# A change to a kernel

A Trainium2 kernel in raw Bass for eight cores. Each change is traced through the code before it is run; then its result is given, and at the end why.

## The inputs

From the reference program:

~~~python
kernel_name = 'mk_prb_d1_jaxref_1024_a4d800'
def setup_inputs(seed: int = 0):
    np.random.seed(seed)
    _w = jnp.asarray
    def _L0_attn_setup():
        import jax, jax.numpy as jnp
        import numpy as np
        B, S, H = (2, 8192, 1024)
        NUM_HEADS = 16
        HEAD_DIM = H // NUM_HEADS
        KERNEL = 7
        DILATION = 1
        SCALE = 1.0 / np.sqrt(HEAD_DIM)
        key = jax.random.key(seed)
        ks = jax.random.split(key, 9)
        init = 0.02
        return {'hidden_states': jax.random.normal(ks[0], (B, S, H), dtype=jnp.float32), 'w_q': jax.random.normal(ks[1], (H, H), dtype=jnp.float32) * init, 'b_q': jnp.zeros((H,), dtype=jnp.float32), 'w_k': jax.random.normal(ks[2], (H, H), dtype=jnp.float32) * init, 'b_k': jnp.zeros((H,), dtype=jnp.float32), 'w_v': jax.random.normal(ks[3], (H, H), dtype=jnp.float32) * init, 'b_v': jnp.zeros((H,), dtype=jnp.float32), 'w_o': jax.random.normal(ks[4], (H, H), dtype=jnp.float32) * init, 'b_o': jnp.zeros((H,), dtype=jnp.float32)}
    _L0_attn_in = _L0_attn_setup()
    def _L0_ffn_setup():
        import jax, jax.numpy as jnp
        import numpy as np
        EPS = 1e-05
        @jax.custom_vjp
        def ste_quantize(w):
            scale = jnp.maximum(jnp.mean(jnp.abs(w)), EPS)
            return jnp.clip(jnp.round(w / scale), -1.0, 1.0)
        def _ste_fwd(w):
            return (ste_quantize(w), None)
        def _ste_bwd(_, g):
            return (g,)
        ste_quantize.defvjp(_ste_fwd, _ste_bwd)
        key = jax.random.key(seed)
        k1, k2 = jax.random.split(key)
        x = jax.random.normal(k1, (8, 8192, 1024), dtype=jnp.float32)
        weight = jax.random.normal(k2, (1024, 1024), dtype=jnp.float32) * 0.02
        return {'x': x, 'weight': weight}
    _L0_ffn_in = _L0_ffn_setup()
    _d = {
        "L0_attn_hidden_states": _L0_attn_in["hidden_states"],
        "L0_attn_w_q": _L0_attn_in["w_q"],
        "L0_attn_b_q": _L0_attn_in["b_q"],
        "L0_attn_w_k": _L0_attn_in["w_k"],
        "L0_attn_b_k": _L0_attn_in["b_k"],
        "L0_attn_w_v": _L0_attn_in["w_v"],
        "L0_attn_b_v": _L0_attn_in["b_v"],
        "L0_attn_w_o": _L0_attn_in["w_o"],
        "L0_attn_b_o": _L0_attn_in["b_o"],
        "L0_ffn_weight": _L0_ffn_in["weight"],
    }
    _x0 = _d["L0_attn_hidden_states"]
    _d["L0_attn_hidden_states"] = jax.random.normal(jax.random.fold_in(jax.random.key(seed), 1), (2, 16384, 1024), dtype=_x0.dtype)
    del _x0
    return _d
~~~

## The kernel

This version passes the check below. Lines that stand in the diff are not repeated here, as marked.

~~~python
import contextlib
import ml_dtypes
import numpy as np
import concourse.bass as bass
import concourse.mybir as mybir
from concourse.bass_utils import run_bass_kernel_spmd
F32 = mybir.dt.float32
BF16 = mybir.dt.bfloat16
AF = mybir.ActivationFunctionType
ALU = mybir.AluOpType
AX = mybir.AxisListType
H = 1024
NH = 16
NC = 8
OWN = 4096
TQ = 122
KW = 128
# ... lines 18 to 29 stand in the diff
        self.count = {}
        self.point = {}
        self.seen = {e: {} for e in self.items}
    def do(self, eng, f, key=None):
        sem = None
        if key is not None:
            sem = eng
            self.count[sem] = self.count.get(sem, 0) + 1
            self.point[key] = (sem, self.count[sem])
        self.items[eng].append((f, sem, 1))
    def dma(self, eng, slot, f, key):
        self.count[slot] = self.count.get(slot, 0) + 16
        self.point[key] = (slot, self.count[slot])
        self.items[eng].append((f, slot, 16))
    def need(self, eng, *keys):
        for key in keys:
            sem, value = self.point[key]
            if self.seen[eng].get(sem, 0) < value:
                self.seen[eng][sem] = value
                self.items[eng].append((None, sem, value))
def build_program():
    nc = bass.Bass("TRN2", target_bir_lowering=False)
    x_h = nc.dram_tensor("x", [ROWS, H], F32, kind="ExternalInput").ap()
    w_h = {n: nc.dram_tensor(n, [H, H], F32, kind="ExternalInput").ap()
           for n in ("wq", "wk", "wv", "wo", "wft")}
    bias_h = nc.dram_tensor("bias", [128, 24], F32, kind="ExternalInput").ap()
    bo_h = nc.dram_tensor("bo", [128, H], F32, kind="ExternalInput").ap()
    id_h = nc.dram_tensor("idm", [128, 128], BF16, kind="ExternalInput").ap()
    mk_h = nc.dram_tensor("mk", [128, 3 * KW], F32, kind="ExternalInput").ap()
# ... lines 59 to 65 stand in the diff
        def sb(name, cols, dt):
            return st.enter_context(nc.sbuf_tensor(name, [128, cols], dt))
# ... lines 68 to 76 stand in the diff
        sm = [sb(f"sm{k}", 8 * KW, F32) for k in range(2)]
# ... lines 78 to 86 stand in the diff
        bias = sb("bias_sb", 24, F32)
        bq8 = sb("bq8", 8, F32)
        bvb = sb("bvb", 8 * 128, BF16)
        ones = sb("ones", 128, F32)
        cst = sb("cst", 4, F32)
        bst = [sb(f"bst{k}", 12, F32) for k in range(2)]
        mv = [sb(f"mv{k}", 4, F32) for k in range(2)]
        nmx = [sb(f"nmx{k}", 8, F32) for k in range(2)]
        den = [sb(f"den{k}", 8, F32) for k in range(2)]
        rec = [sb(f"rec{k}", 8, F32) for k in range(2)]
        wab = sb("wab", 16, F32)
        p_p, p_s, p_f = ps("p_p", 512 * NP), ps("p_s"), ps("p_f")
        p_a = ps("p_a", 512)
# ... lines 100 to 113 stand in the diff
                q.dma("gpsimd", f"{n}{half}", lambda e, k=k: e.dma_start(
                    w_b[n][:, 4 * k * H:(4 * k + 4) * H].rearrange("p (c n) -> p c n", c=4, n=H)[:, :, cols],
                    w_h[n][512 * k:512 * k + 512, cols].rearrange("(c p) n -> p c n", c=4, p=128)),
                    ("w", n, half))
        def constant_load():
            q.dma("sync", "cb", lambda e: e.dma_start(bias[:, :], bias_h[:, :]), "bias")
            q.dma("sync", "cm", lambda e: e.dma_start(mk[:, :], mk_h[:, :]), "mk")
        def consts():
            q.do("vector", lambda e: e.memset(ones[:, :], 1.0))
# ... lines 123 to 128 stand in the diff
            q.do("vector", lambda e: e.tensor_scalar_mul(bq8[:, :], bias[:, 0:8], 0.125), "bq8")
# ... lines 130 to 192 stand in the diff
            jobs[0] += 1
# ... lines 194 to 246 stand in the diff
                q.point[("v", i)] = q.point[("pj", n)]
            v_open[(i, jh)] = (n, bank)
        def v_evict(i, jh):
            n, bank = v_open.pop((i, jh))
            q.need("scalar", ("pj", n))
            if i >= 2:
                q.need("scalar", ("av", i - 2, 1))
            q.do("scalar", lambda e: e.copy(v_sb[i % 2][:, 512 * jh:512 * jh + 512], bank), ("pev", n))
# ... lines 255 to 262 stand in the diff
                for par in range(2):
# ... lines 264 to 272 stand in the diff
            return t[0:n, :].rearrange("p (h n) -> p h n", h=8, n=KW)
        def mask_max(i, hf):
            mt = 0 if i == 0 else (2 if i == NW - 1 else 1)
            q.need("vector", ("s", i, hf), "mk")
            if i >= 1:
                q.need("vector", ("en", i - 1, hf))
            q.do("vector", lambda e: e.tensor_tensor(
                heads(sm[hf]), heads(p_s),
                mk[0:TQ, KW * mt:KW * mt + KW][:, None, :].broadcast_to([TQ, 8, KW]),
                ALU.add), ("sadd", i, hf))
            q.need("vector", ("sadd", i, hf))
            if i >= 1:
                q.need("vector", ("exp", i - 1, hf))
            q.do("vector", lambda e: e.tensor_reduce(
                nmx[hf][0:TQ, :], heads(sm[hf]), AX.X, ALU.max, negate=True), ("nmx", i, hf))
        def exps(i, hf, of=range(8)):
            q.need("scalar", ("nmx", i, hf))
            if i >= 1:
                q.need("scalar", ("rec", i - 1, hf))
            for h in of:
                q.do("scalar", lambda e, h=h: e.activation(
                    sm[hf][0:TQ, KW * h:KW * h + KW], sm[hf][0:TQ, KW * h:KW * h + KW], AF.Exp,
                    bias=nmx[hf][0:TQ, h:h + 1], accum_out=den[hf][0:TQ, h:h + 1]),
                    ("exp", i, hf) if h == 7 else None)
        def weights(i, hf):
            q.need("vector", ("exp", i, hf))
            q.do("vector", lambda e: e.reciprocal(rec[hf][0:TQ, :], den[hf][0:TQ, :]), ("rec", i, hf))
            q.need("vector", ("rec", i, hf))
            if i >= 1:
                q.need("vector", ("et", i - 1, hf))
            else:
                q.need("vector", "en0")
            q.do("vector", lambda e: e.tensor_tensor(
                heads(en[hf]), heads(sm[hf]),
                rec[hf][0:TQ, :][:, :, None].broadcast_to([TQ, 8, KW]), ALU.mult), ("en", i, hf))
        def e_transpose(i, hf):
            q.need("sync", ("en", i, hf), ("av", i - 1, hf) if i >= 1 else ("ternk", 6))
            q.dma("sync", f"te{hf}", lambda e: e.dma_start_transpose(
                et[hf].rearrange("p (h n) -> p h n", h=8, n=KW), en[hf][:, :]), ("et", i, hf))
        def att_v(i, hf):
            q.need("tensor", ("et", i, hf), ("vsb", i, hf))
            if i >= 1 or hf:
                q.need("tensor", ("att", i, 0) if hf else ("att", i - 1, 1))
            for c in range(4):
                for par in range(2):
                    col, h = TQ * c, 4 * par + c
                    q.do("tensor", lambda e, c=4 * hf + c, par=par, col=col, h=h: e.matmul(
                        p_a[64 * par:64 * par + 64, col:col + TQ],
                        v_sb[i % 2][:, 128 * c + 64 * par:128 * c + 64 * par + 64],
# ... lines 322 to 377 stand in the diff
        def wf_abs(k, by):
            q.need(by, ("wf", k))
            if by == "vector":
                q.do("vector", lambda e: e.tensor_reduce(
                    wab[:, k:k + 1], wf32[k], AX.X, ALU.add, apply_absolute_value=True), ("wabs", k))
            else:
                q.do("scalar", lambda e: e.activation(
                    w_b["wft"][:, k * H:(k + 1) * H], wf32[k], AF.Abs, accum_out=wab[:, k:k + 1]),
                    ("wabs", k))
        def wf_scale():
            q.need("vector", *[("wabs", k) for k in range(8)])
            q.do("vector", lambda e: e.tensor_reduce(
                wab[:, 8:9], wab[:, 0:8], AX.X, ALU.add), "wsum")
            q.need("tensor", "wsum")
            q.do("tensor", lambda e: e.matmul(
                p_f[:, 0:1], ones[:, :], wab[:, 8:9], start=True, stop=True), "wtot")
            q.need("vector", "wtot")
            q.do("vector", lambda e: e.tensor_scalar(
                wab[:, 9:10], p_f[:, 0:1], 1.0 / (H * H), 1e-5, ALU.mult, ALU.max), "wscale")
            q.need("vector", "wscale")
# ... lines 398 to 413 stand in the diff
            q.need("tensor", ("w", "wo", jh), "bvb")
            for k in range(8):
                q.do("tensor", lambda e, k=k: e.matmul(
                    bank, bvb[:, 128 * k:128 * k + 128],
                    w_b["wo"][:, k * H + 512 * jh:k * H + 512 * jh + 512],
                    start=(k == 0), stop=(k == 7)), ("pj", n) if k == 7 else None)
            q.need("vector", ("pj", n), "bo")
            q.do("vector", lambda e: e.tensor_tensor(
                brow[:, 512 * jh:512 * jh + 512], bank, brow[:, 512 * jh:512 * jh + 512],
                ALU.add), ("pev", n))
            q.point["brow"] = q.point[("pev", n)]
# ... lines 425 to 469 stand in the diff
        weight_load("wv", 0)
# ... lines 471 to 530 stand in the diff
                    k_job(b + 1, c)
            if n < NW:
                scores(n, 0)
                mask_max(n, 0)
# ... lines 535 to 575 stand in the diff
                    e.wait_ge(sems[sem], n)
                elif sem is None:
                    f(e)
                else:
                    f(e).then_inc(sems[sem], n)
        @block.sync
        def _(e):
            run(e, q.items["sync"])
        @block.gpsimd
        def _(e):
            run(e, q.items["gpsimd"])
        @block.tensor
        def _(e):
            run(e, q.items["tensor"])
        @block.vector
        def _(e):
            run(e, q.items["vector"])
        @block.scalar
        def _(e):
            run(e, q.items["scalar"])
    return nc
def make_masks(core):
    t = np.arange(128)[:, None]
    j = np.arange(KW)[None, :]
    band = (j >= t) & (j <= t + 6)
    m = np.stack([band, band, band])
    half = NC // 2
    if core % half == 0:
        m[0][:, :3] = False
    if core % half == half - 1:
        m[2][:, OWN + 3 - TQ * (NW - 1):] = False
    add = np.where(m, np.float32(0.0), np.float32(NEG)).astype(np.float32)
    return np.ascontiguousarray(add.transpose(1, 0, 2).reshape(128, 3 * KW))
def kernel(L0_attn_hidden_states, L0_attn_w_q, L0_attn_b_q, L0_attn_w_k, L0_attn_b_k,
           L0_attn_w_v, L0_attn_b_v, L0_attn_w_o, L0_attn_b_o, L0_ffn_weight):
    x = np.ascontiguousarray(np.asarray(L0_attn_hidden_states, dtype=np.float32).reshape(-1, H))
    n_tok = x.shape[0]
    assert n_tok == NC * OWN
    xp = np.concatenate([np.zeros((3, H), np.float32), x,
                         np.zeros((ROWS - OWN - 3, H), np.float32)], axis=0)
    def vec(b):
        return np.asarray(b, np.float32).reshape(8, 128).T
    shared = {
        "wq": np.ascontiguousarray(L0_attn_w_q, dtype=np.float32),
        "wk": np.ascontiguousarray(L0_attn_w_k, dtype=np.float32),
        "wv": np.ascontiguousarray(L0_attn_w_v, dtype=np.float32),
        "wo": np.ascontiguousarray(L0_attn_w_o, dtype=np.float32),
        "wft": np.ascontiguousarray(np.asarray(L0_ffn_weight, np.float32).T),
        "bias": np.ascontiguousarray(np.concatenate(
            [vec(L0_attn_b_q), vec(L0_attn_b_k), vec(L0_attn_b_v)], axis=1)),
        "bo": np.ascontiguousarray(np.broadcast_to(
            np.asarray(L0_attn_b_o, np.float32).reshape(1, H), (128, H))),
    }
    nc = build_program()
    in_maps = []
    for c in range(NC):
        in_maps.append({**shared, "idm": np.eye(128).astype(ml_dtypes.bfloat16), "x": np.ascontiguousarray(xp[c * OWN:c * OWN + ROWS]),
                        "mk": make_masks(c)})
    res = run_bass_kernel_spmd(nc, in_maps, core_ids=list(range(NC)))
    out = np.concatenate([r["out"] for r in res.results], axis=0)
    return out.reshape(2, n_tok // 2, H).astype(np.float32)
~~~

## The check

Each version is built for the chip and then run in the instruction-level simulator with its race detector on. The run must end, and the outputs must be finite and agree with the reference within bounds. A version can fail by a data race, a semaphore race, a deadlock, NaN or inf, wrong values, a read of memory that it has not written, or a refusal by the build. The simulator fills memory that was never written with NaN and refuses most reads of bytes that still belong to an earlier tile.

## Change 1, to the kernel above

~~~diff
--- before.py
+++ after.py
@@ -18,12 +18,27 @@
 NW = 34
 BW = 4
 NB = (NW + BW - 1) // BW
-ROWS = TQ * (NW - 1) + KW + 3
+BQ = BW * TQ
+BK = BQ + KW - TQ
+NL = 33
+NO = OWN // KW
+RT = 5
+RC = RT * KW
+AR = 2 * KW
+ROWS = NL * KW
 NEG = -1.0e30
 def nwin(b):
     return min(BW, NW - BW * b)
 def own_rows(i):
     return min(TQ, OWN - TQ * i)
+def first_tile(b):
+    return BQ * b // KW
+def last_tile(b):
+    return (TQ * (BW * b + nwin(b)) + KW - TQ - 1) // KW
+def out_block(t):
+    return min(b for b in range(NB) if first_tile(b) <= t and t + 1 <= last_tile(b))
+def out_step(t):
+    return (KW * t + KW - 1) // TQ
 class Queues:
     def __init__(self):
         self.items = {e: [] for e in ("sync", "gpsimd", "tensor", "vector", "scalar")}
@@ -59,8 +74,9 @@
     out_h = nc.dram_tensor("out", [OWN, H], F32, kind="ExternalOutput").ap()
     q = Queues()
     NX, NR, NP = 3, 4, 3
-    slots = (["cm", "cb", "ci", "bo"] + [f"{n}{k}" for n in ("wq", "wk", "wv", "wo") for k in range(2)] + [f"x{k}" for k in range(NX)] + [f"r{k}" for k in range(NR)]
-             + [f"o{k}" for k in range(NR)] + [f"tx{k}" for k in range(2)] + [f"te{k}" for k in range(2)]
+    tile_of = {out_step(t): t for t in range(NO)}
+    slots = (["cm", "cb", "ci", "bo"] + [f"{n}{k}" for n in ("wq", "wk", "wv", "wo") for k in range(2)] + [f"x{k}" for k in range(5)] + [f"r{k}" for k in range(NR)]
+             + [f"o{k}" for k in range(NR)] + [f"t{k}{j}" for k in range(3) for j in range(RT)] + [f"te{k}" for k in range(2)]
              + [f"f{k}" for k in range(8)])
     with contextlib.ExitStack() as st:
         def sb(name, cols, dt):
@@ -68,9 +84,9 @@
         def ps(name, cols=1024, dt=F32):
             return st.enter_context(nc.psum_tensor(name, [128, cols], dt))
         w_b = {n: sb(n + "_b", 8 * H, BF16) for n in ("wq", "wk", "wv", "wo", "wft")}
-        xnt = [sb(f"xnt{k}", 8 * BW * KW, BF16) for k in range(3)]
-        qt = [sb(f"qt{k}", 8 * BW * TQ, BF16) for k in range(2)]
-        kt = [sb(f"kt{k}", 8 * BW * KW, BF16) for k in range(2)]
+        xnt = [sb(f"xnt{k}", 8 * RC, BF16) for k in range(3)]
+        qt = [sb(f"qt{k}", 8 * BQ + 8, BF16) for k in range(2)]
+        kt = [sb(f"kt{k}", 8 * BK, BF16) for k in range(2)]
         v_sb = [sb(f"v{k}", H, BF16) for k in range(2)]
         x_sb = [sb(f"x{k}", H, F32) for k in range(NX)]
         xn = [sb(f"xn{k}", H, BF16) for k in range(2)]
@@ -78,9 +94,8 @@
         en = [sb(f"en{k}", 8 * KW, BF16) for k in range(2)]
         et2 = sb("et", 2 * H, BF16)
         et = [et2[:, H * k:H * k + H] for k in range(2)]
-        wst = sb("wst", H, F32)
         idm = sb("idm_sb", 128, BF16)
-        att = [sb(f"att{k}", 8 * TQ, BF16) for k in range(2)]
+        att = sb("att", 8 * AR, BF16)
         xr = [sb(f"xr{k}", H, F32) for k in range(NR)]
         brow = sb("brow", H, F32)
         mk = sb("mk_sb", 3 * KW, F32)
@@ -100,14 +115,13 @@
         p_t = p_a[:, :].bitcast(BF16)
         wf32 = ([xr[k][:, :] for k in range(NR)]
                 + [xnt[2][:, 2 * H * k:2 * H * k + 2 * H].bitcast(F32) for k in range(2)]
-                + [et2[:, :].bitcast(F32), wst[:, :]])
+                + [et2[:, :].bitcast(F32), att[:, :].bitcast(F32)])
         sems = {n: st.enter_context(nc.semaphore("s_" + n))
                 for n in ["sync", "gpsimd", "tensor", "vector", "scalar"] + slots}
         block = st.enter_context(nc.Block())
-        def xw(b, c, w, lo, hi):
-            return xnt[b % 3][:, w * H + c * KW + lo:w * H + c * KW + hi]
-        def block_cols(b, k):
-            return xnt[b % 3][:, :].rearrange("p (w c n) -> p w c n", w=BW, c=8, n=KW)[:, :, k, :]
+        def rows_of(b, c, row, n):
+            lo = c * RC + row - KW * first_tile(b)
+            return xnt[b % 3][:, lo:lo + n]
         def weight_load(n, half):
             cols = slice(512 * half, 512 * half + 512)
             for k in range(2):
@@ -123,6 +137,8 @@
             q.do("vector", lambda e: e.memset(cst[:, 0:1], 1e-5))
             for k in range(2):
                 q.do("vector", lambda e, k=k: e.memset(en[k][:, :], 0.0), "en0")
+            for k in range(2):
+                q.do("vector", lambda e, k=k: e.memset(qt[k][:, 8 * BQ:8 * BQ + 8], 0.0), "qt0")
             q.do("vector", lambda e: e.memset(cst[:, 1:2], -0.5), "cst")
         def bias_forms():
             q.need("vector", "bias")
@@ -130,63 +146,69 @@
             q.do("vector", lambda e: e.tensor_copy(
                 bvb[:, :].rearrange("p (c n) -> p c n", c=8, n=128),
                 bias[:, 16:24][:, :, None].broadcast_to([128, 8, 128])), "bvb")
-        def x_load(i):
-            if i >= NX:
-                q.need("sync", ("xn", i - NX))
-            q.dma("sync", f"x{i % NX}", lambda e: e.dma_start(
-                x_sb[i % NX][:, :], x_h[TQ * i:TQ * i + KW, :]), ("x", i))
-        def layer_norm(i):
-            xs, bs, m = x_sb[i % NX], bst[i % 2], mv[i % 2]
-            q.need("vector", ("x", i), "cst")
+        def x_at(r):
+            return {3: sm[0], 4: sm[1]}.get(r, x_sb[r % NX])
+        def x_load(r):
+            if r >= 5:
+                q.need("sync", ("xn", {6: 0, 7: 1}.get(r, r - NX)))
+            q.dma("sync", f"x{r % 5}", lambda e: e.dma_start(
+                x_at(r)[:, :], x_h[KW * r:KW * r + KW, :]), ("x", r))
+        def stats(r):
+            xs, bs, m = x_at(r), bst[r % 2], mv[r % 2]
+            q.need("vector", ("x", r), "cst")
             for k in range(2):
                 q.do("vector", lambda e, k=k: e.bn_stats(
-                    bs[:, 6 * k:6 * k + 6], xs[:, 512 * k:512 * k + 512]), ("bst", i, k))
-            q.need("vector", ("bst", i, 1))
-            if i >= 2:
-                q.need("vector", ("xn", i - 2))
-            q.do("vector", lambda e: e.bn_aggr(m[:, 0:2], bs[:, 0:12]), ("mv", i))
-            q.need("scalar", ("mv", i))
+                    bs[:, 6 * k:6 * k + 6], xs[:, 512 * k:512 * k + 512]), ("bst", r, k))
+            q.need("vector", ("bst", r, 1))
+            if r >= 2:
+                q.need("vector", ("xn", r - 2))
+            q.do("vector", lambda e: e.bn_aggr(m[:, 0:2], bs[:, 0:12]), ("mv", r))
+        def rstd(r):
+            m = mv[r % 2]
+            q.need("scalar", ("mv", r))
             q.do("scalar", lambda e: e.activation(
-                m[:, 2:3], m[:, 1:2], AF.Ln, bias=cst[:, 0:1]), ("ln", i))
-            q.need("scalar", ("ln", i))
+                m[:, 2:3], m[:, 1:2], AF.Ln, bias=cst[:, 0:1]), ("ln", r))
+            q.need("scalar", ("ln", r))
             q.do("scalar", lambda e: e.activation(
-                m[:, 3:4], m[:, 2:3], AF.Exp, scale=cst[:, 1:2]), ("rstd", i))
-        def normalise(i):
-            b, w = divmod(i, BW)
-            xs, m, xo = x_sb[i % NX], mv[i % 2], xn[i % 2]
-            q.need("vector", ("rstd", i))
-            if i >= 2:
-                q.need("vector", ("txn" if i < 2 * BW + 2 else "xnt", i - 2))
-            if i in (2 * BW, 2 * BW + 1):
-                q.need("vector", "wft")
+                m[:, 3:4], m[:, 2:3], AF.Exp, scale=cst[:, 1:2]), ("rstd", r))
+        def normalise(r):
+            xs, m, xo = x_at(r), mv[r % 2], xn[r % 2]
+            q.need("vector", ("rstd", r))
+            if r >= 2:
+                q.need("vector", *xn_read[r - 2])
             q.do("vector", lambda e: e.tensor_scalar(
-                xo[:, :], xs[:, :], m[:, 0:1], m[:, 3:4], ALU.subtract, ALU.mult), ("xn", i))
-        def xnt_free(eng, i):
-            if 2 * BW <= i < 3 * BW:
-                q.need(eng, ("ternk", 4 + (i - 2 * BW) // 2))
-            if i >= 3 * BW:
-                q.need(eng, ("f", i - 3 * BW), ("v", i - 3 * BW), ("qk", i // BW - 3))
-        def xnt_to(i):
-            b, w = divmod(i, BW)
-            return xnt[b % 3][:, w * H:w * H + H].rearrange("p (c n) -> p c n", c=8, n=KW)
-        def xn_by_dma(i):
-            q.need("sync", ("xn", i))
-            xnt_free("sync", i)
-            q.dma("sync", f"tx{i % 2}", lambda e: e.dma_start_transpose(xnt_to(i), xn[i % 2][:, :]),
-                  ("xnt", i))
-        def xn_by_pe(i):
-            q.need("tensor", ("xn", i), "idm")
+                xo[:, :], xs[:, :], m[:, 0:1], m[:, 3:4], ALU.subtract, ALU.mult), ("xn", r))
+        xn_read = {r: [] for r in range(NL)}
+        def region_free(eng, b):
+            if b == 2:
+                q.need(eng, ("ternk", 4), ("ternk", 5))
+            if b >= 3:
+                t = max(t for t in range(NO) if out_block(t) == b - 3)
+                q.need(eng, ("f", t), ("v", BW * (b - 3) + BW - 1), ("qk", b - 3))
+        def region_at(b, r):
+            lo = KW * (r - first_tile(b))
+            return xnt[b % 3][:, :].rearrange("p (c n) -> p c n", c=8, n=RC)[:, :, lo:lo + KW]
+        def xn_by_dma(b, r):
+            q.need("sync", ("xn", r))
+            region_free("sync", b)
+            q.dma("sync", f"t{b % 3}{r - first_tile(b)}", lambda e: e.dma_start_transpose(region_at(b, r), xn[r % 2][:, :]),
+                  ("xnt", b, r))
+            xn_read[r].append(("xnt", b, r))
+        t_last = []
+        def xn_by_pe(r, *blocks):
+            q.need("tensor", ("xn", r), "idm")
             if t_last:
                 q.need("tensor", t_last[-1])
             for c in range(8):
                 q.do("tensor", lambda e, c=c: e.transpose(
-                    p_t[:, KW * c:KW * c + KW], xn[i % 2][:, 128 * c:128 * c + 128], idm[:, :]),
-                    ("txn", i) if c == 7 else None)
-            q.need("scalar", ("txn", i))
-            q.do("scalar", lambda e: e.copy(
-                xnt_to(i), p_t.rearrange("p (c n) -> p c n", c=8, n=KW)), ("xnt", i))
-            t_last.append(("xnt", i))
-        t_last = []
+                    p_t[:, KW * c:KW * c + KW], xn[r % 2][:, 128 * c:128 * c + 128], idm[:, :]),
+                    ("txn", r) if c == 7 else None)
+            xn_read[r].append(("txn", r))
+            for b in blocks:
+                q.need("scalar", ("txn", r))
+                q.do("scalar", lambda e, b=b: e.copy(
+                    region_at(b, r), p_t.rearrange("p (c n) -> p c n", c=8, n=KW)), ("xnt", b, r))
+                t_last.append(("xnt", b, r))
         jobs = [0]
         def next_bank():
             n = jobs[0]
@@ -194,53 +216,55 @@
             if n >= NP:
                 q.need("tensor", ("pev", n - NP))
             return n, p_p[:, 512 * (n % NP):512 * (n % NP) + 512]
+        def tiles_of(b):
+            return range(first_tile(b), last_tile(b) + 1)
         def q_job(b, c):
             n, bank = next_bank()
-            nw = nwin(b)
-            q.need("tensor", ("w", "wq", c // 4), *[("xnt", BW * b + w) for w in range(nw)])
+            m = TQ * nwin(b)
+            q.need("tensor", ("w", "wq", c // 4), *[("xnt", b, r) for r in tiles_of(b)])
             for k in range(8):
                 q.do("tensor", lambda e, k=k: e.matmul(
-                    bank[:, 0:TQ * nw],
+                    bank[:, 0:m],
                     w_b["wq"][:, k * H + 128 * c:k * H + 128 * c + 128],
-                    block_cols(b, k)[:, 0:nw, 3:3 + TQ],
+                    rows_of(b, k, BQ * b + 3, m),
                     start=(k == 0), stop=(k == 7)), ("pj", n) if k == 7 else None)
             q.need("scalar", ("pj", n), "bq8")
             if b >= 2:
                 q.need("scalar", ("s", BW * (b - 2) + BW - 1, 1))
             q.do("scalar", lambda e: e.activation(
-                qt[b % 2][:, c * BW * TQ:c * BW * TQ + TQ * nw], bank[:, 0:TQ * nw], AF.Identity,
+                qt[b % 2][:, c * BQ:c * BQ + m], bank[:, 0:m], AF.Identity,
                 bias=bq8[:, c:c + 1], scale=0.125), ("pev", n))
             q.point[("q", b, c)] = q.point[("pev", n)]
         def k_job(b, c, by="vector"):
             n, bank = next_bank()
-            nw = nwin(b)
-            q.need("tensor", ("w", "wk", c // 4), *[("xnt", BW * b + w) for w in range(nw)])
+            m = TQ * nwin(b) + KW - TQ
+            q.need("tensor", ("w", "wk", c // 4), *[("xnt", b, r) for r in tiles_of(b)])
             for k in range(8):
                 q.do("tensor", lambda e, k=k: e.matmul(
-                    bank[:, 0:KW * nw],
+                    bank[:, 0:m],
                     w_b["wk"][:, k * H + 128 * c:k * H + 128 * c + 128],
-                    block_cols(b, k)[:, 0:nw, :],
+                    rows_of(b, k, BQ * b, m),
                     start=(k == 0), stop=(k == 7)), ("pj", n) if k == 7 else None)
             q.point[("qk", b)] = q.point[("pj", n)]
             q.need(by, ("pj", n), "bias")
             if b >= 2:
                 q.need(by, ("s", BW * (b - 2) + BW - 1, 1))
-            to = kt[b % 2][:, c * BW * KW:c * BW * KW + KW * nw]
+            to = kt[b % 2][:, c * BK:c * BK + m]
             if by == "vector":
                 q.do("vector", lambda e: e.tensor_scalar(
-                    to, bank[:, 0:KW * nw], bias[:, 8 + c:9 + c], None, ALU.add), ("pev", n))
+                    to, bank[:, 0:m], bias[:, 8 + c:9 + c], None, ALU.add), ("pev", n))
             else:
                 q.do("scalar", lambda e: e.activation(
-                    to, bank[:, 0:KW * nw], AF.Identity, bias=bias[:, 8 + c:9 + c]), ("pev", n))
+                    to, bank[:, 0:m], AF.Identity, bias=bias[:, 8 + c:9 + c]), ("pev", n))
             q.point[("k", b, c)] = q.point[("pev", n)]
         v_open = {}
         def v_job(i, jh):
             b, w = divmod(i, BW)
             n, bank = next_bank()
-            q.need("tensor", ("w", "wv", jh), ("xnt", i))
+            q.need("tensor", ("w", "wv", jh), *[("xnt", b, r) for r in tiles_of(b)])
             for k in range(8):
                 q.do("tensor", lambda e, k=k: e.matmul(
-                    bank, xw(b, k, w, 0, KW),
+                    bank, rows_of(b, k, TQ * i, KW),
                     w_b["wv"][:, k * H + 512 * jh:k * H + 512 * jh + 512],
                     start=(k == 0), stop=(k == 7)), ("pj", n) if k == 7 else None)
             if jh == 1:
@@ -255,8 +279,9 @@
             q.point[("vsb", i, jh)] = q.point[("pev", n)]
         def scores(i, hf):
             b, w = divmod(i, BW)
+            q.need("tensor", "qt0")
             for c in range(4 * hf, 4 * hf + 4):
-                q.need("tensor", ("q", b, c), ("k", b, c))
+                q.need("tensor", ("q", b, min(c + 1, 7)), ("k", b, c))
             if i >= 1 or hf:
                 q.need("tensor", ("sadd", i, 0) if hf else ("sadd", i - 1, 1))
             for c in range(4 * hf, 4 * hf + 4):
@@ -264,9 +289,9 @@
                     col = 512 * par + KW * (c % 4)
                     rows = slice(64 * par, 64 * par + 64)
                     q.do("tensor", lambda e, c=c, col=col, rows=rows: e.matmul(
-                        p_s[0:TQ, col:col + KW],
-                        qt[b % 2][rows, c * BW * TQ + w * TQ:c * BW * TQ + w * TQ + TQ],
-                        kt[b % 2][rows, c * BW * KW + w * KW:c * BW * KW + w * KW + KW],
+                        p_s[:, col:col + KW],
+                        qt[b % 2][rows, c * BQ + w * TQ:c * BQ + w * TQ + KW],
+                        kt[b % 2][rows, c * BK + w * TQ:c * BK + w * TQ + KW],
                         start=True, stop=True),
                         ("s", i, hf) if (c % 4 == 3 and par == 1) else None)
         def heads(t, n=TQ):
@@ -322,56 +347,60 @@
                         et[hf][:, KW * h:KW * h + TQ],
                         start=True, stop=True), ("av", i, hf) if (c == 3 and par == 1) else None)
         def att_evict(i, hf):
+            n = own_rows(i)
             q.need("scalar", ("av", i, hf))
-            if i >= 2:
-                q.need("scalar", ("o", i - 2))
-            q.do("scalar", lambda e: e.copy(
-                att[i % 2][:, 4 * TQ * hf:4 * TQ * hf + 4 * TQ], p_a[:, 0:4 * TQ]), ("att", i, hf))
-        def f_proj(i):
-            b, w = divmod(i, BW)
-            q.need("tensor", "wft")
-            if i >= 1:
-                q.need("tensor", ("out", i - 1))
+            if i == 0:
+                q.need("scalar", ("ternk", 7))
+            if TQ * i + n > AR:
+                q.need("scalar", ("o", (TQ * i + n - 1 - AR) // KW))
+            done = 0
+            while done < n:
+                at = (TQ * i + done) % AR
+                m = min(n - done, AR - at)
+                q.do("scalar", lambda e, done=done, at=at, m=m: e.copy(
+                    att[:, :].rearrange("p (c n) -> p c n", c=8, n=AR)[:, 4 * hf:4 * hf + 4, at:at + m],
+                    p_a[:, 0:4 * TQ].rearrange("p (c n) -> p c n", c=4, n=TQ)[:, :, done:done + m]),
+                    ("att", i, hf))
+                done += m
+        def f_proj(t):
+            b = out_block(t)
+            q.need("tensor", "wft", *[("xnt", b, r) for r in (t, t + 1)])
+            if t >= 1:
+                q.need("tensor", ("out", t - 1))
             for k in range(8):
                 for jh in range(2):
                     q.do("tensor", lambda e, k=k, jh=jh: e.matmul(
-                        p_f[0:TQ, 512 * jh:512 * jh + 512], xw(b, k, w, 3, 3 + TQ),
+                        p_f[:, 512 * jh:512 * jh + 512], rows_of(b, k, KW * t + 3, KW),
                         w_b["wft"][:, k * H + 512 * jh:k * H + 512 * jh + 512],
-                        start=(k == 0), stop=False), ("f", i) if (k == 7 and jh == 1) else None)
-        def o_proj(i):
+                        start=(k == 0), stop=False), ("f", t) if (k == 7 and jh == 1) else None)
+        def o_proj(t):
+            i = out_step(t)
             q.need("tensor", ("w", "wo", 0), ("w", "wo", 1), ("att", i, 0))
             for k in range(8):
                 if k == 4:
                     q.need("tensor", ("att", i, 1))
+                lo = k * AR + KW * t % AR
                 for jh in range(2):
-                    q.do("tensor", lambda e, k=k, jh=jh: e.matmul(
-                        p_f[0:TQ, 512 * jh:512 * jh + 512], att[i % 2][:, k * TQ:k * TQ + TQ],
+                    q.do("tensor", lambda e, k=k, jh=jh, lo=lo: e.matmul(
+                        p_f[:, 512 * jh:512 * jh + 512], att[:, lo:lo + KW],
                         w_b["wo"][:, k * H + 512 * jh:k * H + 512 * jh + 512],
-                        start=False, stop=(k == 7)), ("o", i) if (k == 7 and jh == 1) else None)
-        def xr_load(i):
-            if i >= NR:
-                q.need("sync", ("st", i - NR))
-            else:
-                q.need("sync", ("ternk", i))
-            q.dma("sync", f"r{i % NR}", lambda e: e.dma_start(
-                xr[i % NR][:, :], x_h[3 + TQ * i:3 + TQ * i + KW, :]), ("xr", i))
-        def xr_bias(i):
-            n = own_rows(i)
-            q.need("gpsimd", ("xr", i), "brow")
+                        start=False, stop=(k == 7)), ("o", t) if (k == 7 and jh == 1) else None)
+        def xr_load(t):
+            q.need("sync", ("st", t - NR) if t >= NR else ("ternk", t))
+            q.dma("sync", f"r{t % NR}", lambda e: e.dma_start(
+                xr[t % NR][:, :], x_h[3 + KW * t:3 + KW * t + KW, :]), ("xr", t))
+        def xr_bias(t):
+            q.need("gpsimd", ("xr", t), "brow")
             q.do("gpsimd", lambda e: e.tensor_tensor(
-                xr[i % NR][0:n, :], xr[i % NR][0:n, :], brow[0:n, :], ALU.add), ("xrb", i))
-        def out_add(i):
-            n = own_rows(i)
-            q.need("vector", ("o", i), ("xrb", i))
+                xr[t % NR][:, :], xr[t % NR][:, :], brow[:, :], ALU.add), ("xrb", t))
+        def out_add(t):
+            q.need("vector", ("o", t), ("xrb", t))
             q.do("vector", lambda e: e.tensor_tensor(
-                xr[i % NR][0:n, :], p_f[0:n, :], xr[i % NR][0:n, :], ALU.add), ("out", i))
-        def store(i):
-            n = own_rows(i)
-            q.need("sync", ("out", i))
-            m = n // 16 * 16
-            for lo, hi in ((0, m), (m, n)):
-                q.dma("sync", f"o{i % NR}", lambda e, lo=lo, hi=hi: e.dma_start(
-                    out_h[TQ * i + lo:TQ * i + hi, :], xr[i % NR][lo:hi, :]), ("st", i))
+                xr[t % NR][:, :], p_f[:, :], xr[t % NR][:, :], ALU.add), ("out", t))
+        def store(t):
+            q.need("sync", ("out", t))
+            q.dma("sync", f"o{t % NR}", lambda e: e.dma_start(
+                out_h[KW * t:KW * t + KW, :], xr[t % NR][:, :]), ("st", t))
         def wf_load(k):
             q.dma("sync", f"f{k}", lambda e: e.dma_start(
                 wf32[k], w_h["wft"][128 * k:128 * k + 128, :]), ("wf", k))
@@ -398,16 +427,17 @@
             q.do("vector", lambda e: e.tensor_scalar_mul(wab[:, 10:11], wab[:, 9:10], 0.5))
             q.do("vector", lambda e: e.tensor_scalar_mul(wab[:, 11:12], wab[:, 9:10], -0.5), "wthr")
         def wf_tern(j, k):
-            up, dn = w_b["wft"][:, k * H:(k + 1) * H], xn[j % 2]
-            q.need("vector", "wthr", ("txn", 2 * BW - 1))
+            up = w_b["wft"][:, k * H:(k + 1) * H]
+            dn = brow[:, 512 * (j % 2):512 * (j % 2) + 512].bitcast(BF16)
+            q.need("vector", "wthr")
             if j >= 2:
                 q.need("vector", ("tern", j - 2))
             q.do("vector", lambda e: e.tensor_scalar(
                 up, wf32[k], wab[:, 10:11], wab[:, 9:10], ALU.is_gt, ALU.mult))
             q.do("vector", lambda e: e.tensor_scalar(
-                dn[:, :], wf32[k], wab[:, 11:12], wab[:, 9:10], ALU.is_lt, ALU.mult), ("wdn", k))
+                dn, wf32[k], wab[:, 11:12], wab[:, 9:10], ALU.is_lt, ALU.mult), ("wdn", k))
             q.need("vector", ("wdn", k))
-            q.do("vector", lambda e: e.tensor_tensor(up, up, dn[:, :], ALU.subtract), ("tern", j))
+            q.do("vector", lambda e: e.tensor_tensor(up, up, dn, ALU.subtract), ("tern", j))
             q.point["wft"] = q.point[("ternk", k)] = q.point[("tern", j)]
         def bias_half(jh):
             n, bank = next_bank()
@@ -425,45 +455,42 @@
         def bias_row():
             bias_half(0)
             bias_half(1)
-        AHEAD = 2 * BW
-        def block_load(i):
-            if i < NW:
-                x_load(i)
         x_load(0)
         q.dma("sync", "ci", lambda e: e.dma_start(idm[:, :], id_h[:, :]), "idm")
-        x_load(1)
+        for r in (1, 2, 3):
+            x_load(r)
         constant_load()
-        x_load(2)
-        q.need("gpsimd", ("x", 1))
+        q.need("gpsimd", ("x", 2))
         weight_load("wq", 0)
         weight_load("wq", 1)
+        q.need("sync", ("w", "wq", 0))
+        x_load(4)
+        consts()
+        stats(0)
+        rstd(0)
+        for r in range(1, 4):
+            stats(r)
+            normalise(r - 1)
+            rstd(r)
+            xn_by_pe(r - 1, 0)
+        bias_forms()
+        normalise(3)
+        for r in (5, 6, 7):
+            x_load(r)
+        q.need("gpsimd", ("x", 6))
         weight_load("wk", 0)
         weight_load("wk", 1)
-        consts()
-        layer_norm(0)
-        layer_norm(1)
-        normalise(0)
-        x_load(3)
-        xn_by_pe(0)
-        layer_norm(2)
-        normalise(1)
-        xn_by_pe(1)
-        layer_norm(3)
-        normalise(2)
-        xn_by_pe(2)
-        bias_forms()
-        normalise(3)
-        xn_by_pe(3)
-        q.need("sync", ("w", "wq", 1))
-        x_load(4)
+        xn_by_pe(3, 0, 1)
+        for c in range(6):
+            q_job(0, c)
+        for r in range(4, 8):
+            stats(r)
+            rstd(r)
+            normalise(r)
+            xn_by_pe(r, 1)
+            if r in (5, 6):
+                q_job(0, r + 1)
         q.need("sync", ("w", "wk", 0))
-        x_load(5)
-        x_load(6)
-        for c in range(8):
-            q_job(0, c)
-        layer_norm(4)
-        normalise(4)
-        x_load(7)
         for k in range(8):
             wf_load(k)
         q.need("gpsimd", ("wf", 5))
@@ -471,60 +498,71 @@
         weight_load("wv", 1)
         weight_load("wo", 0)
         weight_load("wo", 1)
-        q.dma("sync", "bo", lambda e: e.dma_start(brow[:, :], bo_h[:, :]), "bo")
+        for r in range(8, 8 + NX):
+            x_load(r)
+        for c in range(8):
+            q_job(1, c)
         for c in range(8):
             k_job(0, c)
-            if c % 2 == 1:
-                xn_by_pe(4 + c // 2)
-                if c < 7:
-                    layer_norm(5 + c // 2)
-                    normalise(5 + c // 2)
-        for i in range(2 * BW, 2 * BW + NX):
-            x_load(i)
+            wf_abs(c, "scalar")
         scores(0, 0)
         mask_max(0, 0)
         scores(0, 1)
         mask_max(0, 1)
+        wf_scale()
+        terns = list(enumerate((6, 7, 4, 5, 0, 1, 2, 3)))
         for c in range(8):
-            q_job(1, c)
+            k_job(1, c, "scalar")
             if c >= 1:
                 exps(0, (c - 1) // 4, range(2 * ((c - 1) % 4), 2 * ((c - 1) % 4) + 2))
-            if c in (5, 6, 7):
-                wf_abs({5: 1, 6: 4, 7: 6}[c], "scalar")
+            if c == 4:
+                for j, k in terns[:2]:
+                    wf_tern(j, k)
+                weights(0, 0)
         exps(0, 1, range(6, 8))
-        wf_abs(0, "vector")
-        wf_abs(2, "vector")
-        weights(0, 0)
-        for k in (3, 5, 7):
-            wf_abs(k, "vector")
+        for j, k in terns[2:4]:
+            wf_tern(j, k)
         weights(0, 1)
-        k_job(1, 0, "scalar")
-        k_job(1, 1, "scalar")
-        wf_scale()
-        for j, k in enumerate((6, 4, 5, 0, 1, 2, 3, 7)):
-            wf_tern(j, k)
-        for c in range(2, 8):
-            k_job(1, c, "scalar")
         v_job(0, 0)
         v_evict(0, 0)
         v_job(0, 1)
         v_evict(0, 1)
         e_transpose(0, 0)
         e_transpose(0, 1)
-        xr_load(0)
-        xr_load(1)
+        def stats_of_step(s):
+            b = 2 + s // BW
+            r = first_tile(b) + 1 + s % BW if b < NB else NL
+            return r if b < NB and r <= last_tile(b) else None
+        def late_terns():
+            for j, k in terns[4:]:
+                wf_tern(j, k)
+            q.need("sync", "wft")
+            q.dma("sync", "bo", lambda e: e.dma_start(brow[:, :], bo_h[:, :]), "bo")
+            xr_load(0)
+            xr_load(1)
         for s in range(NW):
             b, w = divmod(s, BW)
             n = s + 1
-            ahead = [i for i in ((AHEAD, AHEAD + 1) if s == 0 else (s + AHEAD + 1,)) if i < NW]
+            t, before = tile_of.get(s), tile_of.get(s - 1)
+            r, after = stats_of_step(s), stats_of_step(s + 1)
             qk = b >= 1 and b + 1 < NB
-            if s + 2 < NW:
-                xr_load(s + 2)
-            if s >= 1:
-                if n < NW:
-                    xr_bias(n)
-                out_add(s - 1)
-                store(s - 1)
+            if before is not None:
+                out_add(before)
+                store(before)
+            if s == 0:
+                stats(r)
+                rstd(r)
+            if r is not None:
+                normalise(r)
+                if w == 0:
+                    xn_by_dma(b + 2, r - 1)
+                xn_by_dma(b + 2, r)
+                if r + NX < NL:
+                    x_load(r + NX)
+            if t is not None and t + 2 < NO:
+                xr_load(t + 2)
+            if t is not None and t >= 1:
+                xr_bias(t)
             if qk:
                 for c in (2 * w, 2 * w + 1):
                     q_job(b + 1, c)
@@ -535,41 +573,42 @@
                 v_job(n, 0)
                 v_evict(n, 0)
                 exps(n, 0)
-            for i in ahead:
-                layer_norm(i)
-            if n < NW:
                 v_job(n, 1)
                 v_evict(n, 1)
                 scores(n, 1)
                 mask_max(n, 1)
-            for i in ahead:
-                normalise(i)
-                xn_by_dma(i)
-                block_load(i + NX)
+            if after is not None:
+                stats(after)
             if n < NW:
                 weights(n, 0)
+            if s == 0:
+                late_terns()
             att_v(s, 0)
             att_evict(s, 0)
             if n < NW:
                 e_transpose(n, 0)
-            f_proj(s)
-            if s == 0:
-                bias_row()
-                xr_bias(0)
-                xr_bias(1)
+            if t is not None:
+                f_proj(t)
             if n < NW:
                 exps(n, 1, range(4))
             att_v(s, 1)
             att_evict(s, 1)
             if n < NW:
                 exps(n, 1, range(4, 8))
+            if after is not None:
+                rstd(after)
+            if n < NW:
                 weights(n, 1)
                 e_transpose(n, 1)
-            o_proj(s)
-        out_add(NW - 1)
-        store(NW - 1)
-        for i in range(NW - NR, NW):
-            q.need("sync", ("st", i))
+            if t == 0:
+                bias_row()
+                xr_bias(0)
+            if t is not None:
+                o_proj(t)
+        out_add(NO - 1)
+        store(NO - 1)
+        for t in range(NO - NR, NO):
+            q.need("sync", ("st", t))
         def run(e, items):
             for f, sem, n in items:
                 if f is None:
~~~

### Trace

1. Hunks in order.
- Constants: BQ=488, BK=494, NL=33, NO=32, RC=640, AR=256, ROWS=4224, plus `first_tile`, `last_tile`, `out_block`, `out_step`.
- Slots: `x0..x4`, `t{k}{j}` (15), one store DMA per `o` slot.
- Buffers: `xnt` 8·640 columns, `qt` 8·488+8, `kt` 8·494; `wst` goes; `att` becomes one ring of 2048 columns and also `wf32[7]`.
- LayerNorm splits into `stats`/`rstd`/`normalise` over 128-row tiles; tiles 3 and 4 load into `sm`.
- Transposes go into per-block regions; q/k/v read `rows_of`; scores use 128 query columns.
- `att_evict` fills the ring; `f_proj`, `o_proj`, `xr`, `out` and `store` run per 128-row tile.
- The ternary scratch moves from `xn` to `brow`; prologue and main loop are reordered.

2. Index functions. `first_tile` for b=0..8 is 0,3,7,11,15,19,22,26,30; `last_tile` is 3,7,11,15,19,22,26,30,32. No block exceeds 5 tiles. For k, the local start plus length is 494 (b=0), 104+494=598 (b=1), 8+494=502 of 512 (b=5), 112+494=606 of 640 (b=6), 64+250=314 of 384 (b=8). All reads stay in transposed tiles. q starts 3 later with a length 6 shorter, so it fits.

3. DRAM bounds. The last `x_load` is r=32, rows 4096..4224 = ROWS. The last `xr_load` ends at 3+31·128+128=4099. On the host, 28672+4224=32896 equals 3+32768+125. Stores cover 32·128=4096 rows.

4. SBUF space in bytes. Weights 81920, xnt 30720, qt 15648, kt 15808, v 4096, x 12288, xn 4096, sm 8192, en 4096, et 4096, idm 256, att 4096, xr 16384, brow 4096, mk 1536, bvb 2048, ones 512, small ones about 530. The sum is about 210,420, against about 208 KiB. It fits.

5. Does the odd `qt` size spoil the 32-byte alignment the Trainium skill asks of a DMA transpose in SBUF? One `qt` is 7824 bytes, 16 off, but the pair is 15648=489·32. `kt` is 7904=247·32. `xn` and `et2` stay aligned with packed placement; `xnt` comes before. Destination steps are 1280 bytes. The strided middle dimension is a form whose bandwidth the Trainium skill reports, so it exists.

6. Prologue loads. r=5 uses x2 and waits xn 2; r=6 uses x0 and waits xn 0; r=7 uses x1 and waits xn 1; from r=8 the wait is r-3, same buffer. Slot `x2` is reused by r=7: could gpsimd's wait on `("x", 2)` overlap it? `q.need("sync", ("w", "wq", 0))` precedes, and that load is issued after the wait. Slot `x1` for r=11 follows the sync wait on `("w", "wk", 0)`, which follows gpsimd's wait on x 6.

7. `sm` as an x buffer. `mask_max(0, 0)` overwrites `sm[0]`, which `normalise(3)` read. Vector waits `("xn", r - 2)` in `stats(5)` and `stats(6)`, so xn 3 and xn 4 are complete before either `sadd`.

8. `xn`, `mv`, `bst` reuse. `normalise(r)` waits every entry of `xn_read[r - 2]`. r=9 waits both `("txn",7)` and `("xnt",2,7)`, appended at s=0. r=13 waits (2,11) and (3,11). At s=16 tile 22 is still in `xn[0]`, since 23 goes to `xn[1]`. `stats(r)` writes `bst` after `normalise(r-2)` waited rstd, hence after bn_aggr; `mv` waits xn r-2.

9. `p_t`. Tile 3 is copied twice by scalar; `t_last[-1]` is the second copy, which the next transpose waits for. `att_v(0,0)` on the same bank follows `q_job(1,*)`, whose tensor waits include `("xnt",1,7)`.

10. Regions. Block 2 overlays `wf32[4]` and `[5]`; its DMA waits ternk 4 and 5, issued before the loop. Block 3 at s=4 waits f 2 (step 3), v 3 (s=2), qk 0. Block 5 at s=12 waits f 10 (step 11); block 8 at s=24 waits f 21, out_step 2815//122=23. All keys exist then. q jobs precede the last k job in tensor order, which the Trainium skill gives for matmuls. Block 5 has four tiles, so s=15 normalises and transposes nothing and s=16 resumes by normalising 23. Slot reuse three blocks later follows these waits.

11. Is the wide score operand fully written? w=3 reads columns 366..494 of a 488 chunk, hence six of chunk c+1. The wait is `("q", b, min(c + 1, 7))`; for c=7 the tail is zeroed under "qt0". Block 8, w=1 reads to 250 with 244 written: the rest is block 6's finite data in the same buffer, waited for earlier. These feed only rows 122..127 of `p_s`, which `heads` drops. Block b+2 writes `qt` only after `("s", ..., 1)` of block b. `kt` reads end at 366+128=494.

12. `att` ring. Window 1 writes 122..243; window 2 writes 244..255 then 0..109 after o 0, issued in step 1. Window 3 waits (487-256)//128=1, issued in step 2. Window 33 has 70 rows and waits o 29, step 31. Any tile waited for ends at or before row 122i-8, so its step is below i. The two-part eviction leaves the key at its last write. `o_proj(t)` waits att of `out_step(t)`, and in-order scalar completions cover earlier windows. ternk 7 is waited at i=0.

13. Output pipeline. `out_step` gives 1,2,3,... and skips 21 (t=19 in 20, t=20 in 22), with no collision. At s=22 `before` is None, because tile 19 was stored at s=21. `f_proj(t)` waits out t-1; `xr_load(t+2)` waits st t-2, already stored. The two groups in `p_f` accumulate into one chain as intended.

14. Ternary scratch in `brow`. `dn` is 512 F32 seen as 1024 BF16, two halves; j waits tern j-2. The `bo` DMA waits "wft", whose point is tern 7 after `late_terns`. `bias_row` at s=1 finds "bo", and `xr_bias(0)` after it finds "brow". `xr_load(0..3)` wait their own ternk.

15. Could the prologue cycle? At c=4 `exps(0,0,6..7)` has set `("exp",0,0)` before `weights(0,0)`. `wf_scale` needs only earlier scalar abs work and masks. At s=0 `e_transpose(1,0)` sits behind the `bo` DMA, which waits on vector terns after `weights(1,0)`; that needs et 0, issued earlier on sync. No cycle.

16. Weighing. No fault was found. The riskiest access is the ring overwrite in `att_evict`, closed by `q.need("scalar", ("o", (TQ * i + n - 1 - AR) // KW))`; next is the 128-column read of `qt`, closed by "qt0" and the c+1 wait. Residual doubt is the strided transpose destination and omitted lines. The forecast is a pass.

Verdict before the run: it passes the check (chance of passing: 84 in 100).

### Result

The version passed the check. It also gave the right result on a Trainium2 chip.

## Why change 1 passed

A near version failed with a semaphore race:

~~~text
SemaphoreRace: SP (I-128) increments semaphore 131:s_tx1 from 48 to 64 and is not ordered after PE (I-1313)'s wait for it >= 48, which can be met by SP (I-116) (incremented it to 48) and also by this update: on hardware the wait may pass after either.
~~~

From that version to this one:

~~~diff
--- before.py
+++ after.py
@@ -77,5 +77,5 @@
     tile_of = {out_step(t): t for t in range(NO)}
     slots = (["cm", "cb", "ci", "bo"] + [f"{n}{k}" for n in ("wq", "wk", "wv", "wo") for k in range(2)] + [f"x{k}" for k in range(5)] + [f"r{k}" for k in range(NR)]
-             + [f"o{k}" for k in range(NR)] + [f"tx{k}" for k in range(2)] + [f"te{k}" for k in range(2)]
+             + [f"o{k}" for k in range(NR)] + [f"t{k}{j}" for k in range(3) for j in range(RT)] + [f"te{k}" for k in range(2)]
              + [f"f{k}" for k in range(8)])
     with contextlib.ExitStack() as st:
@@ -192,5 +192,5 @@
             q.need("sync", ("xn", r))
             region_free("sync", b)
-            q.dma("sync", f"tx{r % 2}", lambda e: e.dma_start_transpose(region_at(b, r), xn[r % 2][:, :]),
+            q.dma("sync", f"t{b % 3}{r - first_tile(b)}", lambda e: e.dma_start_transpose(region_at(b, r), xn[r % 2][:, :]),
                   ("xnt", b, r))
             xn_read[r].append(("xnt", b, r))
~~~

The change could most easily have broken at the transposes' completion counters. The near version used `f"tx{r % 2}"`. Counting odd tiles on `tx1`, block 2 brings 7, 9 and 11 to 16, 32 and 48; tile 11, transposed again for block 3, brings 64. The message names those values, so the pair is PE's wait on `("xnt", 2, 11)` and the increment by `xn_by_dma(3, 11)`.

Both belong to step 4. PE meets its wait in `q_job(2, 0)`. SP waits in `region_free` only for f 2, v 3 and qk 0, and none of these comes after that PE wait. Nor does SP wait for the first transpose of tile 11 to finish: `("xn", 11)` was waited for already, whereas a newly normalised tile r brings the wait on `xn_read[r - 2]` with it. The wait for 48 could therefore be met by either increment.

`f"t{b % 3}{r - first_tile(b)}"` gives each region position its own counter. It is incremented again only three blocks later. By then SP has waited for `("qk", b - 3)`, which PE finishes after `q_job` has waited for every tile of that block. Vector's wait on the counter is covered by `q.need("sync", ("xn", r))`, whose later tile vector normalises after that wait.

The rule that decides lies behind the message: an increment must be ordered after any wait it could also meet, or after the increments that this wait counted. The Trainium skill warns likewise about two DMAs in flight sharing one semaphore.

The trace in hindsight. The forecast was right. Step 16 doubts "omitted lines" that do not exist: every stretch missing from the listing stands in the diff. Step 10 decided it: "Slot reuse three blocks later follows these waits." Recounted, scalar copies fill blocks 0 and 1, so the first counters used again are block 2's, by block 5 at step 12, behind f 10, v 11 and qk 2. That sentence is bare, though: it does not name PE's waits on the counters, and step 16 ranks the `att` ring and the wide `qt` read higher. Step 5 rests partly on a guess, "with packed placement", because the order of the `sb` calls is printed but not how the allocator places them. The pass in the simulator and on the chip settles step 16's open doubt about the strided transpose destination, for this version and these inputs.

To carry over. When DMA transposes begin to write one tile into two overlapping block regions, count each completion semaphore across the block boundary, and check that its next increment waits for work the consumer finishes after its wait on the previous value, or for the increments that this wait counted.
